# A change to a kernel

A Trainium2 kernel in Tile. Each change is traced through the code before it is run; then its result is given, and at the end why.

## The inputs

The reference program's inputs, by name, type and shape:

~~~text
x: float32 [32, 128, 2048]
cond_128: float32 [32, 128]
fside_S_0: float32 [128]
L0_cond_W0: float32 [128, 128]
L0_cond_b0: float32 [128]
L0_cond_W1: float32 [128, 128]
L0_cond_b1: float32 [128]
L0_cond_W2: float32 [128, 8]
L0_cond_b2: float32 [8]
L0_cond_weight: float32 [8, 128, 128, 1]
L0_cond_bias_k: float32 [8, 128]
L0_ffn_W: float32 [2048, 2048]
L0_ffn_bias: float32 [2048]
L0_ffn_A: float32 [16, 16, 2048]
L0_ffn_Bf: float32 [16, 2048, 16]
L0_ffn_coeffs: float32 [16]
L0_ffn_scales: float32 [16]
L1_cond_weight: float32 [128, 32, 9]
L1_cond_c_weight: float32 [128, 128]
L1_ffn_up: float32 [16, 128, 512]
L1_ffn_down: float32 [16, 512, 128]
L1_ffn_perm: int32 [2048]
~~~

## The kernel

This version passes the check below.

~~~python
from contextlib import ExitStack
import concourse.bass as bass
import concourse.tile as tile
from concourse import mybir
from concourse.masks import make_identity
from concourse._compat import with_exitstack
FP = mybir.dt.float32
I32 = mybir.dt.int32
AF = mybir.ActivationFunctionType
ALU = mybir.AluOpType
AX = mybir.AxisListType
PSUM = bass.MemoryType.PSUM
DRAM = bass.MemoryType.DRAM
P = 128
B = 32
L = 2048
QW = 512
KEXP = 8
GR = 4
GC = 32
TAPS = 9
NPH = 4
NK = 4
NM = QW // NK
NQ = QW // 2
NCH = L // P
NH = 16
MC = 4
GB = 4
NG = B // GB
GT = GB * P
SLOTS = 25
SMALLS = (
    ("cond", B), ("W0", P), ("b0", 1), ("W1", P), ("b1", 1), ("W2", KEXP), ("b2", KEXP),
    ("bias_k", KEXP), ("cw", GR * P), ("fside", GR),
)
ROUNDS = ("P1", "P2", "P6", "P7", "P5", "P3", "P4")
THIRD = ("P2", "P6", "P7", "P5", "P3")
SKIP = (("P2", 3),)
@with_exitstack
def adaln_ffn_kernel(
    ctx: ExitStack,
    tc: tile.TileContext,
    x: bass.AP,
    xT: bass.AP,
    smalls: bass.AP,
    mixT: bass.AP,
    WT: bass.AP,
    fbias: bass.AP,
    A: bass.AP,
    BfT: bass.AP,
    coeffs: bass.AP,
    toep: bass.AP,
    ffw: bass.AP,
    perm: bass.AP,
    out: bass.AP,
):
    nc = tc.nc
    dram = ctx.enter_context(tc.tile_pool(name="dram", bufs=1, space=DRAM))
    const = ctx.enter_context(tc.tile_pool(name="const", bufs=1))
    agp = ctx.enter_context(tc.tile_pool(name="agp", bufs=2))
    big = ctx.enter_context(tc.tile_pool(name="big", bufs=SLOTS))
    psum = ctx.enter_context(tc.tile_pool(name="psum", bufs=1, space=PSUM))
    banks = [psum.tile([P, QW], FP, name=f"bank{i}", tag=f"bank{i}") for i in range(8)]
    def slot(name, shape=(P, L)):
        return big.tile(list(shape), FP, name=name, tag="s")
    def bank():
        return banks.pop(0)
    def done(*ps):
        banks.extend(ps)
    def halves(t):
        return [t[:, r * NQ : (r + 1) * NQ] for r in range(2)]
    def scratch(name, shape=(P, L)):
        return dram.tile(list(shape), FP, name=name, tag=name)
    hx_d = [scratch(f"hx_d{g}", (L, 2, GT)) for g in range(NG)]
    wb_d = {
        (kh, oh, kc): scratch(f"wb_d{kh}{oh}{kc}")
        for kh in range(2) for oh in range(2) for kc in range(4)
    }
    t2_d = {kc: scratch(f"t2_d{kc}") for kc in range(4)}
    w1_d = scratch("w1_d", (1, L))
    red_d = scratch("red_d", (P, L // GC))
    tw_d = scratch("tw_d")
    te_d = scratch("te_d", (P, KEXP * P))
    ag_d = [scratch(f"ag_d{i}") for i in range(B // NCH)]
    part_d = {
        (n, g): scratch(f"{n}_d{g}")
        for n in ("s2", "p1", "u1", "u2", "u3", "c00", "c01", "c10", "c11")
        for g in range(NG)
    }
    ident = const.tile([B, B], FP, name="ident", tag="ident")
    make_identity(nc, ident)
    mix = const.tile([P, KEXP, P], FP, name="mix", tag="mix")
    att_bc = const.tile([P, B * KEXP], FP, name="att_bc", tag="att_bc")
    aggb = const.tile([P, B], FP, name="aggb", tag="aggb")
    ctxb = const.tile([P, GR, B], FP, name="ctxb", tag="ctxb")
    ctx34 = const.tile([P, GR, B], FP, name="ctx34", tag="ctx34")
    pos = const.tile([P, NH], I32, name="pos", tag="pos")
    row = const.tile([P, NH], I32, name="row", tag="row")
    orow = const.tile([P, NG, NH], I32, name="orow", tag="orow")
    wsc = const.tile([P, 2], FP, name="wsc", tag="wsc")
    cs = const.tile([P, 4], FP, name="cs", tag="cs")
    a_sb = [slot(f"a_sb{h}", (P, 4, 2, 2, P)) for h in range(2)]
    bf_sb = [slot(f"bf_sb{h}", (P, 2, 2, QW)) for h in range(2)]
    def a_load(h, k0, k1):
        nc.sync.dma_start(
            a_sb[h][:, k0:k1].rearrange("p k c t i -> p (k c t i)"),
            A[:, (4 * h + k0) * QW : (4 * h + k1) * QW],
        )
    def a_scale(h, k0, k1):
        for c in range(2):
            cols = a_sb[h][:, k0:k1, c]
            nc.vector.tensor_scalar(cols, cols, wsc[:, c : c + 1], None, ALU.mult)
    def b_load(h, q, o0=0, n=QW, eng=nc.sync):
        eng.dma_start(bf_sb[h][:, q, :, o0 : o0 + n], BfT[:, 2 * h + q, :, o0 : o0 + n])
    def warm_up():
        t = slot("warm", (P, QW))
        nc.vector.memset(t, 0.0)
        pw = bank()
        for n in (QW, QW, NQ):
            nc.tensor.matmul(pw[:, 0:n], lhsT=t[:, 0:P], rhs=t[:, 0:n], start=True, stop=True)
        done(pw)
    wsum = slot("wsum", (P, 2, 2, QW))
    def w_load(kh, oh, kc):
        t = slot(f"w_{kh}{oh}{kc}", (P, 2, 2, QW))
        nc.sync.dma_start(t.rearrange("p k o c -> p (k o c)"), WT[kh, oh, kc])
        return t
    def w_store(k, t):
        nc.gpsimd.dma_start(wb_d[k], t.rearrange("p k o c -> p (k o c)"))
    def w_make(k, t, between=lambda: None):
        kh, oh, kc = k
        for oi in range(2):
            for ki in range(2):
                pw = bank()
                n = QW // 2 if k == (0, 0, 0) and oi == 0 else QW
                for o0 in range(0, QW, n):
                    for c in range(2):
                        nc.tensor.matmul(
                            pw[:, o0 : o0 + n], lhsT=a_sb[kh][:, kc, c, ki],
                            rhs=bf_sb[oh][:, oi, c, o0 : o0 + n], start=(c == 0), stop=(c == 1),
                        )
                nc.vector.tensor_tensor(t[:, ki, oi], pw, t[:, ki, oi], ALU.add)
                done(pw)
                between()
        w_store(k, t)
    def a_combine(kh, tt):
        s = slot(f"sa_{kh}", (P, 4, 4, P))
        x11, x12, x21, x22 = (a_sb[kh][:, :, c, ki] for ki in range(2) for c in range(2))
        tt(s[:, 0], x21, x22, ALU.add)
        tt(s[:, 1], s[:, 0], x11, ALU.subtract)
        tt(s[:, 2], x11, x21, ALU.subtract)
        tt(s[:, 3], x12, s[:, 1], ALU.subtract)
        return {
            "P1": x11, "P2": x12, "P3": s[:, 3], "P4": x22,
            "P5": s[:, 0], "P6": s[:, 1], "P7": s[:, 2],
        }
    def b_combine(oh, tt):
        t = slot(f"tb_{oh}", (P, 4, QW))
        b11, b12, b21, b22 = (bf_sb[oh][:, oi, c] for c in range(2) for oi in range(2))
        parts = [
            (t[:, 0], b12, b11), (t[:, 1], b22, t[:, 0]), (t[:, 2], b22, b12), (t[:, 3], b21, t[:, 1])
        ]
        def part():
            if parts:
                tt(*parts.pop(0), ALU.subtract)
        return part, {
            "P1": b11, "P2": b21, "P3": b22, "P4": t[:, 3],
            "P5": t[:, 0], "P6": t[:, 1], "P7": t[:, 2],
        }
    def w_make_two(ks, ts, sa, tb):
        pxs, pys, pzs = ([bank() for _ in ks] for _ in range(3))
        def product(n, ps, first, last, ki, oi):
            for (_, _, kc), p, t in zip(ks, ps, ts):
                nc.tensor.matmul(
                    p, lhsT=sa[n][:, kc], rhs=tb[n], start=first, stop=last, skip_group_check=True
                )
                nc.vector.tensor_tensor(t[:, ki, oi], p, t[:, ki, oi], ALU.add)
        product("P1", pxs, True, False, 0, 0)
        product("P2", pzs, True, True, 0, 0)
        done(*pzs)
        product("P6", pxs, False, False, 0, 1)
        product("P5", pys, True, False, 1, 1)
        product("P7", pxs, False, False, 1, 1)
        product("P3", pys, False, True, 0, 1)
        done(*pys)
        product("P4", pxs, False, True, 1, 0)
        done(*pxs)
        for k, t in zip(ks, ts):
            w_store(k, t)
    def row_sums(oh, t):
        for ki in range(2):
            nc.vector.tensor_tensor(wsum[:, oh], wsum[:, oh], t[:, ki], ALU.add)
    def inner_weights(name, ts, between=lambda kc: None):
        t1, t2, t4 = (slot(f"{name}_t{k}", (P, 4, QW)) for k in (1, 2, 4))
        tt = nc.gpsimd.tensor_tensor
        for kc, t in enumerate(ts):
            between(kc)
            b11, b12, b21, b22 = (t[:, ki, oi] for ki in range(2) for oi in range(2))
            tt(t1[:, kc], b12, b11, ALU.subtract)
            tt(t2[:, kc], b22, t1[:, kc], ALU.subtract)
            tt(t4[:, kc], b21, t2[:, kc], ALU.subtract)
        for t in ts:
            tt(t[:, 0, 1], t[:, 1, 1], t[:, 0, 1], ALU.subtract)
        return {
            "t4": t4,
            "P1": [t[:, 0, 0] for t in ts], "P2": [t[:, 1, 0] for t in ts],
            "P3": [t[:, 1, 1] for t in ts], "P7": [t[:, 0, 1] for t in ts],
            "P4": [t4[:, kc] for kc in range(4)], "P5": [t1[:, kc] for kc in range(4)],
            "P6": [t2[:, kc] for kc in range(4)],
        }
    def x_load(g, tp, kh):
        t = slot(f"xt_{g}{tp}{kh}", (P, 2, 2, QW))
        nc.sync.dma_start(t.rearrange("p k s c -> p (k s c)"), xT[g, tp, kh])
        return t
    def part_load(n, g, shape=(P, 2, 2, QW)):
        t = slot(f"{n}_{g}", shape)
        nc.sync.dma_start(t.rearrange("p k s c -> p (k s c)"), part_d[n, g])
        return t
    def part_store(n, g, t, eng=nc.gpsimd):
        eng.dma_start(part_d[n, g], t.rearrange("p k s c -> p (k s c)"))
    def pieces(out, a, b, op):
        for i in range(2):
            for j in range(2):
                nc.gpsimd.tensor_tensor(out[:, i, j], a[:, i, j], b[:, i, j], op)
    def x_loads(r, g):
        return {
            "P1": lambda: [x_load(g, 0, 0)],
            "P2": lambda: [x_load(g, 0, 1)],
            "P6": lambda: [x_load(g, 1, 0), x_load(g, 1, 1), x_load(g, 0, 0)],
            "P7": lambda: [x_load(g, 0, 0), x_load(g, 1, 0)],
            "P5": lambda: [x_load(g, 1, 0), x_load(g, 1, 1)],
            "P4": lambda: [x_load(g, 1, 1)],
            "P3": lambda: [x_load(g, 0, 1), part_load("s2", g)],
        }[r]()
    def x_combine(r, g, ts):
        a = ts[0]
        tt = nc.gpsimd.tensor_tensor
        if r == "P6":
            b, a, c = ts
            pieces(b, b, a, ALU.add)
            pieces(a, b, c, ALU.subtract)
            part_store("s2", g, a)
        if r in ("P7", "P5", "P3"):
            pieces(a, a, ts[1], ALU.add if r == "P5" else ALU.subtract)
        xa[steps.index((r, g))] = a
        s = slot(f"s_{r}{g}", (P, 4, QW))
        a11, a12, a21, a22 = a[:, 0, 0], a[:, 1, 0], a[:, 0, 1], a[:, 1, 1]
        tt(s[:, 0], a21, a22, ALU.add)
        tt(s[:, 1], s[:, 0], a11, ALU.subtract)
        tt(s[:, 2], a11, a21, ALU.subtract)
        tt(s[:, 3], a12, s[:, 1], ALU.subtract)
        return {
            "P1": a11, "P2": a12, "P3": s[:, 3], "P4": a22,
            "P5": s[:, 0], "P6": s[:, 1], "P7": s[:, 2],
        }
    xa = {}
    ADDED = {
        "P1": [(None, "p1")],
        "P2": [("p1", "c00")],
        "P6": [("p1", "u1")],
        "P7": [("u1", "u2")],
        "P5": [("u1", "u3"), ("u2", "c11")],
        "P4": [("u2", "c10")],
        "P3": [("u3", "c01")],
    }
    def multiply(r, g, lhs, rhs, olds, between):
        px, py, pz = bank(), bank(), bank()
        accs = olds if olds[0] is not None else [slot(f"m_{r}{g}", (P, 2, 2, QW))]
        fresh = set()
        def add(si, oi, ps):
            for acc in accs:
                to = acc[:, si, oi]
                if olds[0] is not None or (si, oi) in fresh:
                    nc.vector.tensor_tensor(to, ps, to, ALU.add)
                else:
                    nc.scalar.copy(to, ps)
            fresh.add((si, oi))
        def product(k, ps, first, last):
            for kc in range(4):
                nc.tensor.matmul(
                    ps, lhsT=lhs[k][:, bass.ts(kc, P)], rhs=rhs[k][kc],
                    start=first and kc == 0, stop=last and kc == 3, skip_group_check=True,
                )
        product("P1", px, True, False)
        add(0, 0, px)
        between(0)
        product("P2", pz, True, True)
        add(0, 0, pz)
        done(pz)
        between(1)
        product("P6", px, False, False)
        add(0, 1, px)
        between(2)
        product("P5", py, True, False)
        add(1, 1, py)
        between(3)
        product("P7", px, False, False)
        add(1, 1, px)
        between(4)
        product("P3", py, False, True)
        add(0, 1, py)
        done(py)
        between(5)
        product("P4", px, False, True)
        add(1, 0, px)
        done(px)
        for (_, new), acc in zip(ADDED[r], accs):
            part_store(new, g, acc, nc.sync)
    def third_weights(name, rhs):
        others, quarters = [], []
        for i, k in enumerate(("P2", "P4")):
            t = slot(f"{name}_q{i}", (P, 4, 2, NQ))
            q = {"P1": [], "P2": [], "P3": [], "P4": [], "P5": [], "P6": [], "P7": []}
            for kc in range(2):
                (r11, r12), (r21, r22) = (halves(rhs[k][2 * h + kc]) for h in range(2))
                for n, r in zip(q, (r11, r21, r22, t[:, 3, kc], t[:, 0, kc], t[:, 1, kc], t[:, 2, kc])):
                    q[n].append(r)
                if i == 0:
                    tt = nc.gpsimd.tensor_tensor
                    tt(t[:, 0, kc], r12, r11, ALU.subtract)
                    tt(t[:, 1, kc], r22, t[:, 0, kc], ALU.subtract)
                    others.append((t[:, 2, kc], r22, r12))
                    others.append((t[:, 3, kc], r21, t[:, 1, kc]))
            quarters.append(q)
        for op in others:
            nc.gpsimd.tensor_tensor(*op, ALU.subtract)
        (r11, r12), (r21, r22) = (
            [rhs["t4"][:, 2 * h : 2 * h + 2, n * NQ : (n + 1) * NQ] for n in range(2)]
            for h in range(2)
        )
        ops = [
            (t[:, 0], r12, r11), (t[:, 1], r22, t[:, 0]), (t[:, 2], r22, r12), (t[:, 3], r21, t[:, 1])
        ]
        return quarters, ops
    def in_pair(r, g):
        return r in THIRD and (r, g // 2) not in SKIP
    def third_inputs(i, eng):
        (x11, x12), (x21, x22) = (
            [xa[n][:, 1, :, h * NQ : (h + 1) * NQ] for h in range(2)] for n in (i, i + 1)
        )
        tt = eng.tensor_tensor
        t = slot(f"sq_{i}", (P, 4, 2, NQ))
        tt(t[:, 0], x21, x22, ALU.add)
        tt(t[:, 1], t[:, 0], x11, ALU.subtract)
        tt(t[:, 2], x11, x21, ALU.subtract)
        tt(t[:, 3], x12, t[:, 1], ALU.subtract)
        return {
            "P1": x11, "P2": x12, "P3": t[:, 3], "P4": x22,
            "P5": t[:, 0], "P6": t[:, 1], "P7": t[:, 2],
        }
    def multiply_third(r, g, lhs, rhs, olds, between, quarters, sq):
        px, py = bank(), bank()
        if sq:
            qx, qy, qz = bank(), bank(), bank()
            both = [held.pop(), olds]
        def add(si, oi, ps):
            for acc in olds:
                nc.vector.tensor_tensor(acc[:, si, oi], ps, acc[:, si, oi], ALU.add)
        def product(k, ps, first, last):
            for kc in range(4):
                nc.tensor.matmul(
                    ps, lhsT=lhs[k][:, bass.ts(kc, P)], rhs=rhs[k][kc],
                    start=first and kc == 0, stop=last and kc == 3, skip_group_check=True,
                )
        def quarter(k, ps, first, last, *to):
            if not sq:
                return
            for i, out in enumerate(halves(ps)):
                for kc in range(2):
                    nc.tensor.matmul(
                        out, lhsT=sq[k][:, i, bass.ts(kc, P)], rhs=quarters[i][k][kc],
                        start=first and i == 0 and kc == 0, stop=last and i == 1 and kc == 1,
                        skip_group_check=True,
                    )
            for b, h in to:
                for acc in both[b]:
                    part = acc[:, :, 0, h * NQ : (h + 1) * NQ]
                    nc.vector.tensor_tensor(
                        part, ps.rearrange("p (s n) -> p s n", s=2), part, ALU.add
                    )
        product("P1", px, True, False)
        add(0, 0, px)
        between(0)
        quarter("P1", qx if sq else None, True, False, (0, 0))
        quarter("P2", qz if sq else None, True, True, (0, 0))
        if sq:
            done(qz)
        product("P5", py, True, False)
        add(1, 1, py)
        between(1)
        quarter("P6", qx if sq else None, False, False, (0, 1))
        quarter("P5", qy if sq else None, True, False, (1, 1))
        product("P6", px, False, False)
        add(0, 1, px)
        between(2)
        quarter("P7", qx if sq else None, False, False, (1, 1))
        quarter("P3", qy if sq else None, False, True, (0, 1))
        if sq:
            done(qy)
        product("P3", py, False, True)
        add(0, 1, py)
        done(py)
        between(3)
        quarter("P4", qx if sq else None, False, True, (1, 0))
        if sq:
            done(qx)
        product("P7", px, False, True)
        add(1, 1, px)
        add(1, 0, px)
        done(px)
        between(4)
        between(5)
        if not sq:
            held.append(olds)
            return
        for b, accs in enumerate(both):
            for (_, new), acc in zip(ADDED[r], accs):
                part_store(new, g - 1 + b, acc, nc.sync)
    held = []
    def outer_weights(r, kc):
        def get(d):
            t = slot(f"wo_{r}{kc}", (P, 2, 2, QW))
            nc.sync.dma_start(t.rearrange("p k o c -> p (k o c)"), d)
            return t
        def w(kh, oh):
            return wb_d[kh, oh, kc]
        srcs = {
            "P6": [w(1, 1), w(0, 1), w(0, 0)],
            "P7": [w(1, 1), w(0, 1)],
            "P5": [w(0, 1), w(0, 0)],
            "P4": [w(1, 0), t2_d[kc]],
            "P3": [w(1, 1)],
        }[r]
        ts = [get(d) for d in srcs]
        def combine():
            if len(ts) > 1:
                pieces(ts[0], ts[0], ts[1], ALU.subtract)
            if len(ts) > 2:
                pieces(ts[0], ts[0], ts[2], ALU.add)
                nc.gpsimd.dma_start(t2_d[kc], ts[0].rearrange("p k o c -> p (k o c)"))
            return ts[0]
        return combine
    ags = {}
    late, ins, pms, xgs, x1ts, va, vb, hts, open_ = {}, {}, {}, {}, {}, {}, {}, {}, {}
    def mixed_kernel(b, ks):
        if ks[0] == 0:
            ags[b] = agp.tile([P, P], FP, name=f"ags_{b}", tag="ag")
        ag = ags[b]
        for k in ks:
            att = att_bc[:, b * KEXP + k : b * KEXP + k + 1]
            if k == 0:
                nc.vector.tensor_scalar(ag, mix[:, 0], att, None, ALU.mult)
            else:
                nc.vector.scalar_tensor_tensor(ag, mix[:, k], att, ag, ALU.mult, ALU.add)
        if ks[-1] == KEXP - 1:
            nc.scalar.dma_start(ag_d[b // NCH][:, bass.ts(b % NCH, P)], ags.pop(b))
    def mix_loads(b):
        g, tp, s = b // GB, b % GB // 2, b % 2
        ag = agp.tile([P, P], FP, name=f"agl_{b}", tag="ag")
        nc.sync.dma_start(ag, ag_d[b // NCH][:, bass.ts(b % NCH, P)])
        u = slot(f"u_{b}", (P, NPH, QW))
        for oh in range(2):
            nc.sync.dma_start(
                u[:, 2 * oh : 2 * oh + 2].rearrange("p o c -> p (o c)"),
                part_d[f"c{tp}{oh}", g][:, s * 1024 : (s + 1) * 1024],
            )
        xt = slot(f"x_{b}", (P, NPH, QW))
        nc.sync.dma_start(xt.rearrange("p f n -> p (f n)"), x[b])
        ins[b] = u, xt, ag
    def mix_bias(b):
        xt = ins[b][1]
        for f in range(NPH):
            nc.gpsimd.tensor_tensor(xt[:, f], xt[:, f], late["fb"][:, f], ALU.add)
    def mix_begin(b):
        pms[b] = [bank() for f in range(NPH)]
        for f, pm in enumerate(pms[b]):
            nc.scalar.mul(pm, late["w1"][:, f], aggb[:, b : b + 1])
    def mix_work(b):
        u, xt, ag = ins.pop(b)
        c, j = divmod(b, 2)
        if j == 0:
            xgs[c] = [slot(f"xg_{c}_{i}", (P, 2, 2, QW)) for i in range(2)]
        for f, pm in enumerate(pms.pop(b)):
            nc.tensor.matmul(
                pm, lhsT=ag, rhs=u[:, f], start=False, stop=True, skip_group_check=True
            )
            nc.vector.tensor_tensor(xt[:, f], pm, xt[:, f], ALU.add)
            done(pm)
            for i in range(2):
                nc.sync.dma_start(
                    xgs[c][i][f * GC : (f + 1) * GC, :, j], xt[i * 2 * GC : (i + 1) * 2 * GC, f]
                )
    def store(c, o, h, t):
        g, j = c // 2, c % 2
        nc.sync.dma_start(
            hx_d[g][:, o, j * 2 * P : (j + 1) * 2 * P].rearrange(
                "(p h s) t -> p h s t", h=2, s=2 * NM // GC
            )[:, h],
            t.rearrange("p k s j r c -> p (k s) (j r c)"),
        )
    def rows_tile(name):
        return slot(name, (P, 2, NM // GC, 2, GR, GC))
    def rows(t, k, i, v):
        for r in range(2):
            nc.vector.transpose(
                t[:, k, :, :, 2 * i + r].rearrange("p s j c -> p j s c"),
                v[:, r].rearrange("p j (s c) -> p j s c", c=GC),
            )
    def residual_rows(c, j, h):
        if j == 0:
            x1ts[c, h] = rows_tile(f"x1t_{c}{h}")
        t = x1ts[c, h]
        for k in range(2):
            for i in range(2):
                n0 = (2 * h + k) * NM
                nc.vector.transpose(
                    t[:, k, :, j, 2 * i : 2 * i + 2].rearrange("p s r c -> p r s c"),
                    xgs[c][i][:, :, j, n0 : n0 + NM].rearrange("p r (s c) -> p r s c", c=GC),
                )
        if j == 1:
            store(c, 1, h, x1ts.pop((c, h)))
    def conv_inputs(c, i, part):
        xg = xgs[c][i].rearrange("p r j n -> p (r j) n")
        d = [xg[:, :, k * NM : (k + 1) * NM] for k in range(NK)]
        tt, stt = nc.vector.tensor_tensor, nc.vector.scalar_tensor_tensor
        low, high = xg[:, :, 0 : 2 * NM], xg[:, :, 2 * NM : 4 * NM]
        if i == 0 and part == 0:
            vb[c] = slot(f"vb_{c}", (P, 2, 2, 4 * NM))
        if part < 2:
            if part == 0:
                va[c, i] = slot(f"va_{c}{i}", (P, 4, 4 * NM))
            v = [va[c, i][:, q].rearrange("p (r m) -> p r m", r=4) for q in range(4)]
            oes = [
                vb[c][:, h].rearrange("p q (r m) -> p (q r m)", r=4).rearrange(
                    "p (r k m) -> p r (k m)", r=4, k=2
                )
                for h in (1 - i, i)
            ]
            (o0, e0), (o1, e1) = ((t[:, :, 0:NM], t[:, :, NM : 2 * NM]) for t in oes)
            if part == 0:
                stt(oes[0], low, -4.0, high, ALU.mult, ALU.add)
                tt(v[0], e0, o0, ALU.add)
                tt(oes[1], high, low, ALU.subtract)
                stt(v[2], o1, 2.0, e1, ALU.mult, ALU.add)
            else:
                tt(v[1], e0, o0, ALU.subtract)
                stt(v[3], o1, -2.0, e1, ALU.mult, ALU.add)
        else:
            v0, v5 = (vb[c][:, i, q].rearrange("p (r m) -> p r m", r=4) for q in range(2))
            stt(v0, d[1], -5.0, d[3], ALU.mult, ALU.add)
            stt(v5, d[2], -1.25, d[0], ALU.mult, ALU.add)
            w0, w5 = v0[:, :, 1:NM], v5[:, :, 0 : NM - 1]
            stt(w0, d[3][:, :, 0 : NM - 1], 4.0, w0, ALU.mult, ALU.add)
            stt(w5, d[0][:, :, 1:NM], 0.25, w5, ALU.mult, ALU.add)
    def conv_product(ps, k, i, v, first, last):
        for r, (out, rhs) in enumerate(zip(halves(ps), halves(v))):
            w = late["tw"][:, k - 1] if 1 <= k <= 4 else late["te"][:, k // 5]
            nc.tensor.matmul(
                out, lhsT=w[:, 2 * i + r], rhs=rhs,
                start=first and r == 0, stop=last and r == 1, skip_group_check=True,
            )
    def biased(out, ps, c, i, bias, scale):
        for r in range(2):
            for j in range(2):
                part = slice((2 * r + j) * NM, (2 * r + j + 1) * NM)
                b = 2 * c + j
                nc.scalar.activation(
                    out[:, part], ps[:, part], AF.Identity,
                    bias=bias[:, 2 * i + r, b : b + 1], scale=scale,
                )
    def conv_tile(c, i, name):
        return agp.tile([P, QW], FP, name=f"{name}_{c}{i}", tag=name, bufs=1)
    def conv_begin(c, i):
        px, py = bank(), bank()
        v = va[c, i]
        conv_product(px, 1, i, v[:, 0], True, False)
        conv_product(py, 3, i, v[:, 2], True, False)
        q, s = conv_tile(c, i, "cq"), conv_tile(c, i, "cs")
        biased(q, px, c, i, ctxb, 2.0)
        nc.scalar.mul(s, py, 2.0)
        open_[c, i] = px, py, q, s
    def conv_middle(c, i):
        px, py, q, s = open_[c, i]
        v = va[c, i]
        conv_product(px, 2, i, v[:, 1], False, False)
        conv_product(py, 4, i, v[:, 3], False, True)
        r = conv_tile(c, i, "cr")
        biased(r, py, c, i, ctxb, 2.0)
        nc.vector.tensor_tensor(q, q, px, ALU.subtract)
        nc.vector.tensor_tensor(s, s, py, ALU.subtract)
        nc.vector.tensor_tensor(v[:, 2], px, r, ALU.add)
        done(py)
        open_[c, i] = px, q, s, r
    def conv_end(c, i):
        px, q, s, r = open_.pop((c, i))
        y = va[c, i]
        pd = bank()
        conv_product(pd, 5, i, vb[c][:, i, 1], True, True)
        conv_product(px, 0, i, vb[c][:, i, 0], False, True)
        stt = nc.vector.scalar_tensor_tensor
        nc.vector.tensor_tensor(y[:, 1], q, s, ALU.add)
        stt(q, s, 4.0, q, ALU.mult, ALU.add)
        nc.vector.tensor_tensor(y[:, 3], pd, q, ALU.add)
        biased(y[:, 0], px, c, i, ctx34, 1.0)
        done(pd, px)
        stt(y[:, 0], r, 0.25, y[:, 0], ALU.mult, ALU.add)
    def conv_rows(c, i):
        if i == 0:
            hts[c] = [rows_tile(f"ht_{c}{h}") for h in range(2)]
        y = va.pop((c, i))
        for k in (1, 2, 3, 0):
            rows(hts[c][k // 2], k % 2, i, y[:, k].rearrange("p (r j m) -> p r j m", r=2, j=2))
        if i == 1:
            for h, t in enumerate(hts.pop(c)):
                store(c, 0, h, t)
    def stage(k, f):
        for c in range(B // 2):
            n = k - (8 * c - 21)
            if -2 <= n <= 9:
                f(c, n)
    def stage_first(c, n):
        if n in (-2, 1):
            mix_loads(2 * c + (n == 1))
        if n in (-1, 2):
            mix_bias(2 * c + (n == 2))
    def stage_second(c, n):
        if n in (6, 9):
            conv_middle(c, int(n == 9))
        if n in (5, 8):
            conv_inputs(c, int(n == 8), 1)
        if n in (0, 2):
            mix_begin(2 * c + n // 2)
    def stage_third(k):
        stage(k, third_products)
        stage(k, third_rest)
    def third_products(c, n):
        if n in (5, 8):
            conv_begin(c, int(n == 8))
        if n in (6, 9):
            conv_end(c, int(n == 9))
        if n in (0, 2):
            mix_work(2 * c + n // 2)
    def third_rest(c, n):
        if n in (6, 9):
            conv_rows(c, int(n == 9))
        if n == 3:
            residual_rows(c, 0, 0)
            residual_rows(c, 0, 1)
        if n in (4, 5, 7, 8):
            conv_inputs(c, int(n > 5), 2 * (n in (5, 8)))
        if n in (4, 5):
            residual_rows(c, 1, n - 4)
        if n == 8:
            xgs.pop(c)
    ws = []
    t_ring, gl_ring = [], []
    def rings():
        for i in range(3):
            t = slot(f"t_{i}", (P, 2, 2, GT))
            t_ring.extend(t[:, j] for j in range(2))
        for i in range(2):
            t = slot(f"gl_{i}", (P, MC, GT))
            gl_ring.extend(t[:, m] for m in range(MC))
    def gather(g, h, t):
        nc.gpsimd.indirect_dma_start(
            out=t.rearrange("p k t -> p (k t)"), out_offset=None,
            in_=hx_d[g].rearrange("l k t -> l (k t)"),
            in_offset=bass.IndirectOffsetOnAxis(ap=row[:, h : h + 1], axis=0),
        )
    def gather_two(k):
        for i in range(2):
            ts[k + i] = t_ring.pop(0)
            gather(*heads[k + i], ts[k + i])
    def ffn_up(g, h, t):
        gl = [gl_ring.pop(0) for m in range(MC)]
        w = ws[h // 2][:, h % 2]
        for m in range(MC):
            pu = bank()
            nc.tensor.matmul(
                pu, lhsT=w[:, m * P : (m + 1) * P], rhs=t[:, 0], start=True, stop=True
            )
            nc.scalar.activation(gl[m], pu, AF.Gelu)
            done(pu)
        return gl
    def ffn_down(g, h, gl, t):
        pd = bank()
        w = ws[h // 2][:, h % 2]
        for m in range(MC):
            nc.tensor.matmul(
                pd, lhsT=w[:, (MC + m) * P : (MC + m + 1) * P], rhs=gl[m],
                start=(m == 0), stop=(m == MC - 1),
            )
        gl_ring.extend(gl)
        nc.vector.tensor_tensor(t[:, 1], pd, t[:, 1], ALU.add)
        done(pd)
        nc.gpsimd.indirect_dma_start(
            out=out, out_offset=bass.IndirectOffsetOnAxis(ap=orow[:, g, h : h + 1], axis=0),
            in_=t[:, 1], in_offset=None,
        )
        t_ring.append(t)
    def pair(k):
        t = slot(f"ws{k}", (P, 2, 8 * P))
        nc.sync.dma_start(t.rearrange("p h w -> p (h w)"), ffw[k])
        ws.append(t)
    def late_loads():
        late["tw"] = slot("tw_l", (P, 4, GR, P))
        nc.sync.dma_start(late["tw"].rearrange("p k r c -> p (k r c)"), tw_d)
        late["w1"] = slot("w1", (P, NPH, QW))
        nc.sync.dma_start(late["w1"].rearrange("p f n -> p (f n)"), w1_d.to_broadcast([P, L]))
        late["fb"] = slot("fb", (P, NPH, QW))
        nc.sync.dma_start(
            late["fb"].rearrange("p f n -> p (f n)"), fbias.to_broadcast([P, L])
        )
    def small():
        sm = slot("small")
        used = [0]
        def take(rows, cols):
            used[0] += cols
            return sm[0:rows, used[0] - cols : used[0]]
        cond_s, w0, b0s, w1, b1s, w2, b2s, bk, cw, fb = (take(P, n) for _, n in SMALLS)
        nc.scalar.dma_start(sm[:, 0 : used[0]], smalls)
        nc.scalar.dma_start(pos, perm)
        nc.scalar.dma_start(mix, mixT)
        h0, h1 = take(P, B), take(P, B)
        lg, ex, att = (take(B, KEXP) for _ in range(3))
        mx, su, rs = (take(B, 1) for _ in range(3))
        adiag = take(B, B * KEXP)
        ones = take(P, P)
        nc.gpsimd.memset(ones, 1.0)
        yield
        p0 = bank()
        nc.tensor.matmul(p0[:, :B], lhsT=w0, rhs=cond_s, start=True, stop=True)
        nc.scalar.activation(h0, p0[:, :B], AF.Gelu, bias=b0s)
        done(p0)
        yield
        p1 = bank()
        nc.tensor.matmul(p1[:, :B], lhsT=w1, rhs=h0, start=True, stop=True)
        nc.scalar.activation(h1, p1[:, :B], AF.Gelu, bias=b1s)
        done(p1)
        yield
        p2 = bank()
        nc.tensor.matmul(p2[:B, :KEXP], lhsT=h1, rhs=w2, start=True, stop=True)
        nc.vector.tensor_tensor(lg, p2[:B, :KEXP], b2s[0:B], ALU.add)
        done(p2)
        nc.vector.tensor_reduce(mx, lg, AX.X, ALU.max)
        nc.vector.tensor_scalar(lg, lg, mx, None, ALU.subtract)
        nc.scalar.activation(ex, lg, AF.Exp)
        nc.vector.tensor_reduce(su, ex, AX.X, ALU.add)
        nc.vector.reciprocal(rs, su)
        nc.vector.tensor_scalar(att, ex, rs, None, ALU.mult)
        nc.vector.tensor_tensor(
            adiag.rearrange("b (c k) -> b c k", k=KEXP),
            ident.unsqueeze(2).to_broadcast([B, B, KEXP]),
            att.unsqueeze(1).to_broadcast([B, B, KEXP]),
            ALU.mult,
        )
        yield
        p3 = bank()
        nc.tensor.matmul(p3[:, : B * KEXP], lhsT=ones[0:B], rhs=adiag, start=True, stop=True)
        nc.vector.tensor_copy(att_bc, p3[:, : B * KEXP])
        done(p3)
        ab = att_bc.rearrange("p (b k) -> p b k", k=KEXP)
        nc.vector.tensor_scalar(aggb, ab[:, :, 0], bk[:, 0:1], None, ALU.mult)
        for k in range(1, KEXP):
            nc.vector.scalar_tensor_tensor(
                aggb, ab[:, :, k], bk[:, k : k + 1], aggb, ALU.mult, ALU.add
            )
        yield
        for r in range(GR):
            p4 = bank()
            nc.tensor.matmul(
                p4[:, :B], lhsT=cw[:, r * P : (r + 1) * P], rhs=cond_s, start=True, stop=True
            )
            nc.vector.tensor_scalar(ctxb[:, r], p4[:, :B], fb[:, r : r + 1], None, ALU.add)
            done(p4)
        nc.vector.tensor_scalar(ctx34, ctxb, 0.75, None, ALU.mult)
        yield
        nc.vector.tensor_scalar(row, pos, 3, 9, ALU.bitwise_and, ALU.logical_shift_left)
        nc.vector.tensor_scalar(
            orow[:, 0], pos, 0x1FC, None, ALU.bitwise_and
        )
        nc.vector.tensor_scalar(orow[:, 1], pos, 9, None, ALU.logical_shift_right)
        nc.vector.tensor_tensor(row, row, orow[:, 0], ALU.add)
        nc.vector.tensor_tensor(row, row, orow[:, 1], ALU.add)
        for g in range(NG):
            nc.vector.tensor_scalar(orow[:, g], pos, g * L, None, ALU.add)
        yield
        while len(made) < 16:
            yield
        wsq = slot("wsq", (P, NPH, 16, GC))
        red, four = take(P, 4 * 16), take(GC, 4 * 4 * 16)
        col, line = take(GC, 4 * 16), take(GC, 4 * 16)
        for o in range(NPH):
            nc.vector.transpose(wsq[:, o].rearrange("p j c -> p (j c)"), wsum[:, o // 2, o % 2])
            nc.vector.tensor_reduce(red[:, o * 16 : (o + 1) * 16], wsq[:, o], AX.X, ALU.add)
        yield
        nc.scalar.dma_start(red_d, red)
        yield
        nc.scalar.dma_start(
            four.rearrange("c (g j) -> c g j", g=4), red_d.rearrange("(g c) j -> c g j", g=4)
        )
        yield
        nc.vector.tensor_reduce(col, four.rearrange("c (g j) -> c j g", g=4), AX.X, ALU.add)
        nc.vector.transpose(line, col)
        yield
        nc.scalar.dma_start(
            w1_d.rearrange("u (h j c) -> (u j) h c", h=2, c=GC),
            line.rearrange("j (h c) -> j h c", c=GC),
        )
        yield
        tw, t1 = slot("tw", (P, 4, GR, P)), slot("t1", (P, 4, GR, P))
        nc.sync.dma_start(t1[:, 0:3], toep)
        yield
        yield
        T0, T1, T2 = (t1[:, i] for i in range(3))
        stt = nc.vector.scalar_tensor_tensor
        nc.vector.tensor_tensor(tw[:, 1], T0, T2, ALU.add)
        nc.scalar.mul(tw[:, 1], tw[:, 1], -1 / 6)
        yield
        stt(tw[:, 0], T1, -1 / 6, tw[:, 1], ALU.mult, ALU.add)
        stt(tw[:, 1], T1, 1 / 6, tw[:, 1], ALU.mult, ALU.add)
        yield
        stt(tw[:, 3], T2, 4.0, T0, ALU.mult, ALU.add)
        nc.scalar.mul(tw[:, 3], tw[:, 3], 1 / 12)
        yield
        stt(tw[:, 2], T1, 1 / 6, tw[:, 3], ALU.mult, ALU.add)
        stt(tw[:, 3], T1, -1 / 6, tw[:, 3], ALU.mult, ALU.add)
        nc.sync.dma_start(tw_d, tw.rearrange("p k r c -> p (k r c)"))
        yield
        nc.scalar.mul(T0, T0, 0.25)
        nc.scalar.mul(T1, T2, 4.0)
        nc.sync.dma_start(te_d, t1[:, 0:2].rearrange("p k r c -> p (k r c)"))
        yield
    ctx.enter_context(tc.manual_schedule())
    made = []
    blocks = [
        (kh, oh, kc) for kh, oh in ((0, 0), (0, 1), (1, 1), (1, 0)) for kc in range(4)
    ]
    steps = [(r, g) for r in ROUNDS for g in range(NG)]
    warm_up()
    nc.scalar.dma_start(cs, coeffs)
    nc.vector.tensor_tensor(wsc, cs[:, 0:2], cs[:, 2:4], ALU.mult)
    a_load(0, 0, 1)
    a_scale(0, 0, 1)
    b_load(0, 0, 0, QW // 2, nc.scalar)
    b_load(0, 0, QW // 2, QW // 2)
    b_load(0, 1)
    a_load(0, 1, 4)
    a_scale(0, 1, 4)
    wt = {k: w_load(*k) for k in blocks[0:2]}
    for q in range(2):
        b_load(1, q)
    wt[blocks[2]] = w_load(*blocks[2])
    xs = {0: [x_load(0, 0, 0)]}
    wt[blocks[3]] = w_load(*blocks[3])
    for k in blocks[4:6]:
        wt[k] = w_load(*k)
    nc.gpsimd.memset(wsum, 0.0)
    lhs, sa, tb = {}, {}, {}
    sa[0] = a_combine(0, nc.gpsimd.tensor_tensor)
    first = [wt.pop(k) for k in blocks[0:4]]
    part, tb[1] = b_combine(1, nc.vector.tensor_tensor)
    def make_first(kc):
        t = first[kc]
        if kc == 3:
            w_make(blocks[kc], t, part)
        else:
            w_make(blocks[kc], t)
        made.append(blocks[kc])
        if kc == 2:
            lhs[0] = x_combine(*steps[0], xs.pop(0))
        nc.gpsimd.tensor_tensor(wsum[:, 0, 1], wsum[:, 0, 1], t[:, 0, 1], ALU.add)
    rhs = inner_weights("P1", first, make_first)
    a_load(1, 0, 4)
    unsummed, unsummed_first = [], list(first)
    olds = {}
    chain = small()
    nxt, waiting, ts = {}, {}, {}
    heads = [(g, h) for g in range(NG) for h in range(NH)]
    def olds_load(i):
        r, g = steps[i]
        olds[i] = [old and part_load(old, g) for old, _ in ADDED[r]]
    for i, (r, g) in enumerate(steps):
        ri = i // NG
        last_round = ri + 1 == len(ROUNDS)
        if i + 1 < len(steps):
            if i + 1 not in xs:
                xs[i + 1] = x_loads(*steps[i + 1])
            if not last_round:
                lhs[i + 1] = x_combine(*steps[i + 1], xs.pop(i + 1))
                if r in THIRD and g == 0:
                    quarters, quarter_ops = third_weights(r, rhs)
                if in_pair(r, g) and g % 2 == 0 and g > 0 and r != "P6":
                    sq = third_inputs(i, nc.gpsimd)
        if i == 0:
            olds_load(0)
        if i + 1 < len(steps) and not last_round:
            olds_load(i + 1)
        ahead = i + 2 < len(steps) and ri > 0 and not last_round
        if ahead and steps[i + 2][0] != "P6":
            xs[i + 2] = x_loads(*steps[i + 2])
        if g == NG - (1 if ri else 2) and ri < len(ROUNDS) - 1:
            nxt = inner_weights(ROUNDS[ri + 1], [nxt[kc] for kc in range(4)])
        if ri == 0:
            ks = blocks[4 + 2 * g : 6 + 2 * g]
            if ks:
                two = [wt.pop(k) for k in ks]
                w_make_two(ks, two, sa[ks[0][0]], tb[ks[0][1]])
                made.extend(ks)
                if g == 1:
                    a_scale(1, 0, 4)
                    sa[1] = a_combine(1, nc.gpsimd.tensor_tensor)
                if g == 3:
                    part, tb[0] = b_combine(0, nc.gpsimd.tensor_tensor)
                    for _ in range(4):
                        part()
                for k, t in zip(ks, two):
                    unsummed.append((k[1], t))
                    if k[:2] == (1, 0):
                        nxt[k[2]] = t
        elif ri + 1 < len(ROUNDS):
            for k, combine in waiting.items():
                nxt[k] = combine()
            waiting = {}
            if 2 <= g < 6:
                waiting[g - 2] = outer_weights(ROUNDS[ri + 1], g - 2)
        if last_round and g == 0:
            late_loads()
        if last_round and g == 2:
            late["te"] = mix.rearrange("p (k r) c -> p k r c", k=2)
            nc.sync.dma_start(mix.rearrange("p k c -> p (k c)"), te_d)
        k0 = 3 * (g - NG)
        if last_round:
            stage(k0, stage_first)
        def between(j):
            b = (ri - 1) * (NG - 2) + g + 1 if ri > 0 else g - (NG - 2)
            if (g in range(1, NG - 1) if ri > 0 else g >= NG - 2) and b < B and j < KEXP // 2:
                mixed_kernel(b, (2 * j, 2 * j + 1))
            if ri == 0 and j == 2:
                for k in blocks[6 + 2 * g : 8 + 2 * g]:
                    wt[k] = w_load(*k)
            if r in THIRD and j < 4 and quarter_ops:
                nc.vector.tensor_tensor(*quarter_ops.pop(0), ALU.subtract)
            if j == 3 and ahead and steps[i + 2][0] == "P6":
                xs[i + 2] = x_loads(*steps[i + 2])
            if ri == 0 and j in (1, 3) and unsummed:
                row_sums(*unsummed.pop())
            if ri == 0 and j == 5 and unsummed_first:
                t = unsummed_first.pop(0)
                tt = nc.vector.tensor_tensor
                tt(wsum[:, 0, 0], wsum[:, 0, 0], t[:, 0, 0], ALU.add)
                tt(wsum[:, 0], wsum[:, 0], t[:, 1], ALU.add)
            if last_round:
                if j == 3 and i + 1 < len(steps):
                    lhs[i + 1] = x_combine(*steps[i + 1], xs.pop(i + 1))
                    olds_load(i + 1)
                if j == 4 and i + 2 < len(steps):
                    xs[i + 2] = x_loads(*steps[i + 2])
                if j in (2, 4):
                    stage(k0 + j // 2, stage_first)
                if j % 2:
                    stage_third(k0 + j // 2)
                else:
                    stage(k0 + j // 2, stage_second)
        if in_pair(r, g):
            multiply_third(
                r, g, lhs.pop(i), rhs, olds.pop(i), between, quarters, sq if g % 2 else None
            )
        else:
            multiply(r, g, lhs.pop(i), rhs, olds.pop(i), between)
        xa.pop(i - 1, None)
        if in_pair(r, g) and g % 2 == 0 and (g == 0 or r == "P6"):
            sq = third_inputs(i, nc.vector)
        next(chain, None)
        if i > 5:
            next(chain, None)
        if last_round and g >= 6:
            pair(g - 6)
        if last_round and g == 7:
            rings()
            gather_two(0)
        if g == NG - 1 and ri + 1 < len(ROUNDS):
            rhs = nxt
            nxt = {}
    before = None
    for k, (g, h) in enumerate(heads):
        if k % 2 == 0 and k + 2 < len(heads):
            gather_two(k + 2)
        stage(k, stage_first)
        if k % 2 == 0 and k // 2 + 2 < NH // 2:
            pair(k // 2 + 2)
        t = ts.pop(k)
        gl = ffn_up(g, h, t)
        stage(k, stage_second)
        if before is not None:
            ffn_down(*before)
        stage_third(k)
        before = (g, h, gl, t)
    ffn_down(*before)
def kernel(**inputs):
    import numpy as np
    import concourse.bacc as bacc
    from concourse.bass_utils import run_bass_kernel_spmd
    a = {k: np.asarray(v) for k, v in inputs.items()}
    order = np.arange(L).reshape(NM, NK, NPH).transpose(2, 1, 0).ravel()
    chan = np.arange(P).reshape(2, 2, GC).transpose(0, 2, 1).ravel()
    cw = a["L1_cond_weight"].reshape(GR, GC, GC, TAPS)
    toep = np.zeros((NPH, GC, 3, GR, NPH, GC), cw.dtype)
    for i in range(NPH):
        for j in range(NPH):
            for s in range(3):
                k = NPH * (s - 1) + i - j + TAPS // 2
                if 0 <= k < TAPS:
                    toep[i, :, s, :, j, :] = cw[:, :, :, k].transpose(2, 0, 1)
    A = a["L0_ffn_A"].reshape(2, P, 2, 2, 4, P)
    BfT = a["L0_ffn_Bf"].transpose(0, 2, 1).reshape(2, P, L)
    WT = a["L0_ffn_W"].T[:, order].reshape(2, 2, 4, P, 2, 2, QW)
    xT = a["x"].reshape(NG, 2, 2, P, 2, 2, 4, P)
    down = a["L1_ffn_down"].reshape(NH, MC, P, P).transpose(0, 2, 1, 3).reshape(NH, P, MC * P)
    ffw = np.concatenate([a["L1_ffn_up"], down], axis=2)
    cw1 = a["L1_cond_c_weight"].T.reshape(P, GR, 1, GC)
    smalls = {
        "cond": a["cond_128"].T,
        "W0": a["L0_cond_W0"],
        "b0": a["L0_cond_b0"],
        "W1": a["L0_cond_W1"],
        "b1": a["L0_cond_b1"],
        "W2": a["L0_cond_W2"],
        "b2": np.tile(a["L0_cond_b2"], (P, 1)),
        "bias_k": a["L0_cond_bias_k"].T[chan],
        "cw": np.tile(cw1, (1, 1, NPH, 1)),
        "fside": np.tile(a["fside_S_0"].reshape(GR, GC).T, (NPH, 1)),
    }
    laid = {
        "x": a["x"][:, chan][:, :, order],
        "xT": xT.transpose(0, 1, 4, 7, 5, 2, 6, 3).reshape(NG, 2, 2, P, L),
        "smalls": np.concatenate([smalls[n].reshape(P, w) for n, w in SMALLS], axis=1),
        "mixT": a["L0_cond_weight"][..., 0].transpose(2, 0, 1)[:, :, chan],
        "WT": WT.transpose(0, 4, 2, 3, 1, 5, 6).reshape(2, 2, 4, P, L),
        "fbias": a["L0_ffn_bias"].reshape(1, L)[:, order],
        "A": A.transpose(1, 2, 4, 0, 3, 5).reshape(P, 2 * L),
        "BfT": BfT[:, :, order].reshape(2, P, 4, QW).transpose(1, 2, 0, 3),
        "coeffs": np.concatenate(
            [np.repeat(a[f"L0_ffn_{n}"], 16).reshape(2, P).T for n in ("coeffs", "scales")], axis=1
        ),
        "toep": toep.reshape(P, 3, GR, P),
        "ffw": ffw.reshape(NH // 2, 2, P, 8 * P).transpose(0, 2, 1, 3).reshape(NH // 2, P, L),
        "perm": a["L1_ffn_perm"].reshape(NH, P).T,
    }
    nc = bacc.Bacc("TRN2", target_bir_lowering=False, num_devices=1, dynamic_dma_scratch_size=8192)
    arrays, args = {}, []
    for name, v in laid.items():
        v = np.ascontiguousarray(v)
        arrays[f"in_{name}"] = v
        args.append(
            nc.dram_tensor(f"in_{name}", v.shape, mybir.dt.from_np(v.dtype), kind="ExternalInput").ap()
        )
    args.append(nc.dram_tensor("out_0", (NG * L, GT), FP, kind="ExternalOutput").ap())
    with tile.TileContext(nc) as tc:
        adaln_ffn_kernel(tc, *args)
    r = run_bass_kernel_spmd(nc, [arrays], core_ids=[0])
    o = r.results[0]["out_0"].reshape(NG, L, GB, P)
    return np.ascontiguousarray(o.transpose(0, 2, 3, 1)).reshape(B, P, L)
~~~

## The check

Each version is built for the chip and then run in the instruction-level simulator with its race detector on. The run must end, and the outputs must be finite and agree with the reference within bounds. A version can fail by a data race, a semaphore race, a deadlock, NaN or inf, wrong values, a read of memory that it has not written, or a refusal by the build. The simulator fills memory that was never written with NaN and refuses most reads of bytes that still belong to an earlier tile. Tile gives a tile its slot at its first write; tiles of one tag take their slots in the order in which the code first writes them, while other ready work may be reordered; a deadlock over slots is found when the kernel is built.

## Change 1, to the kernel above

~~~diff
--- before.py
+++ after.py
@@ -35,8 +35,11 @@
     ("bias_k", KEXP), ("cw", GR * P), ("fside", GR),
 )
 ROUNDS = ("P1", "P2", "P6", "P7", "P5", "P3", "P4")
-THIRD = ("P2", "P6", "P7", "P5", "P3")
-SKIP = (("P2", 3),)
+PAIRS = {
+    "P1": (3,), "P2": (0, 1, 2), "P6": (0, 1, 2, 3), "P7": (0, 1, 2, 3),
+    "P5": (0, 1, 2, 3), "P3": (0, 1, 2, 3), "P4": (0, 1),
+}
+ENDS = ("P1", "P4")
 @with_exitstack
 def adaln_ffn_kernel(
     ctx: ExitStack,
@@ -333,7 +336,7 @@
         ]
         return quarters, ops
     def in_pair(r, g):
-        return r in THIRD and (r, g // 2) not in SKIP
+        return g // 2 in PAIRS[r]
     def third_inputs(i, eng):
         (x11, x12), (x21, x22) = (
             [xa[n][:, 1, :, h * NQ : (h + 1) * NQ] for h in range(2)] for n in (i, i + 1)
@@ -350,21 +353,29 @@
         }
     def multiply_third(r, g, lhs, rhs, olds, between, quarters, sq):
         px, py = bank(), bank()
+        accs = olds if olds[0] is not None else [slot(f"m_{r}{g}", (P, 2, 2, QW))]
+        fresh = set()
         if sq:
-            qx, qy, qz = bank(), bank(), bank()
-            both = [held.pop(), olds]
+            both = [held.pop(), accs]
         def add(si, oi, ps):
-            for acc in olds:
-                nc.vector.tensor_tensor(acc[:, si, oi], ps, acc[:, si, oi], ALU.add)
+            for acc in accs:
+                to = acc[:, si, oi]
+                if olds[0] is not None or (si, oi) in fresh:
+                    nc.vector.tensor_tensor(to, ps, to, ALU.add)
+                else:
+                    nc.scalar.copy(to, ps)
+            fresh.add((si, oi))
         def product(k, ps, first, last):
             for kc in range(4):
                 nc.tensor.matmul(
                     ps, lhsT=lhs[k][:, bass.ts(kc, P)], rhs=rhs[k][kc],
                     start=first and kc == 0, stop=last and kc == 3, skip_group_check=True,
                 )
-        def quarter(k, ps, first, last, *to):
-            if not sq:
-                return
+        def quarter(k, to):
+            if k in ("P1", "P5", "P2"):
+                qs[k] = bank()
+            ps = qs[{"P6": "P1", "P7": "P1", "P4": "P1", "P3": "P5"}.get(k, k)]
+            first, last = k in ("P1", "P2", "P5"), k in ("P2", "P3", "P4")
             for i, out in enumerate(halves(ps)):
                 for kc in range(2):
                     nc.tensor.matmul(
@@ -372,46 +383,53 @@
                         start=first and i == 0 and kc == 0, stop=last and i == 1 and kc == 1,
                         skip_group_check=True,
                     )
-            for b, h in to:
-                for acc in both[b]:
-                    part = acc[:, :, 0, h * NQ : (h + 1) * NQ]
-                    nc.vector.tensor_tensor(
-                        part, ps.rearrange("p (s n) -> p s n", s=2), part, ALU.add
-                    )
+            b, h = to
+            for acc in both[b]:
+                part = acc[:, :, 0, h * NQ : (h + 1) * NQ]
+                nc.vector.tensor_tensor(
+                    part, ps.rearrange("p (s n) -> p s n", s=2), part, ALU.add
+                )
+            if last:
+                done(ps)
+        qs = {}
+        turns = [
+            (("P1", (0, 0)), ("P2", (0, 0))), (("P6", (0, 1)), ("P5", (1, 1))),
+            (("P7", (1, 1)), ("P3", (0, 1))), (("P4", (1, 0)),),
+        ]
+        def turn(n, now):
+            if sq and now:
+                for k, to in turns[n]:
+                    quarter(k, to)
+        early = r not in ENDS
         product("P1", px, True, False)
         add(0, 0, px)
         between(0)
-        quarter("P1", qx if sq else None, True, False, (0, 0))
-        quarter("P2", qz if sq else None, True, True, (0, 0))
-        if sq:
-            done(qz)
+        turn(0, early)
         product("P5", py, True, False)
         add(1, 1, py)
         between(1)
-        quarter("P6", qx if sq else None, False, False, (0, 1))
-        quarter("P5", qy if sq else None, True, False, (1, 1))
+        turn(1, early)
         product("P6", px, False, False)
         add(0, 1, px)
         between(2)
-        quarter("P7", qx if sq else None, False, False, (1, 1))
-        quarter("P3", qy if sq else None, False, True, (0, 1))
-        if sq:
-            done(qy)
+        turn(2, early)
         product("P3", py, False, True)
         add(0, 1, py)
         done(py)
         between(3)
-        quarter("P4", qx if sq else None, False, True, (1, 0))
-        if sq:
-            done(qx)
+        turn(3, early)
         product("P7", px, False, True)
         add(1, 1, px)
         add(1, 0, px)
         done(px)
+        turn(0, not early)
         between(4)
+        turn(1, not early)
+        turn(2, not early)
         between(5)
+        turn(3, not early)
         if not sq:
-            held.append(olds)
+            held.append(accs)
             return
         for b, accs in enumerate(both):
             for (_, new), acc in zip(ADDED[r], accs):
@@ -875,7 +893,7 @@
     unsummed, unsummed_first = [], list(first)
     olds = {}
     chain = small()
-    nxt, waiting, ts = {}, {}, {}
+    nxt, waiting, ts, quarter_ops = {}, {}, {}, []
     heads = [(g, h) for g in range(NG) for h in range(NH)]
     def olds_load(i):
         r, g = steps[i]
@@ -888,7 +906,7 @@
                 xs[i + 1] = x_loads(*steps[i + 1])
             if not last_round:
                 lhs[i + 1] = x_combine(*steps[i + 1], xs.pop(i + 1))
-                if r in THIRD and g == 0:
+                if g == 2 * PAIRS[r][0]:
                     quarters, quarter_ops = third_weights(r, rhs)
                 if in_pair(r, g) and g % 2 == 0 and g > 0 and r != "P6":
                     sq = third_inputs(i, nc.gpsimd)
@@ -925,6 +943,7 @@
             if 2 <= g < 6:
                 waiting[g - 2] = outer_weights(ROUNDS[ri + 1], g - 2)
         if last_round and g == 0:
+            quarters, quarter_ops = third_weights(r, rhs)
             late_loads()
         if last_round and g == 2:
             late["te"] = mix.rearrange("p (k r) c -> p k r c", k=2)
@@ -939,7 +958,7 @@
             if ri == 0 and j == 2:
                 for k in blocks[6 + 2 * g : 8 + 2 * g]:
                     wt[k] = w_load(*k)
-            if r in THIRD and j < 4 and quarter_ops:
+            if j < 4 and quarter_ops:
                 nc.vector.tensor_tensor(*quarter_ops.pop(0), ALU.subtract)
             if j == 3 and ahead and steps[i + 2][0] == "P6":
                 xs[i + 2] = x_loads(*steps[i + 2])
@@ -969,8 +988,8 @@
         else:
             multiply(r, g, lhs.pop(i), rhs, olds.pop(i), between)
         xa.pop(i - 1, None)
-        if in_pair(r, g) and g % 2 == 0 and (g == 0 or r == "P6"):
-            sq = third_inputs(i, nc.vector)
+        if in_pair(r, g) and g % 2 == 0 and (g == 0 or r == "P6" or last_round):
+            sq = third_inputs(i, nc.gpsimd if last_round else nc.vector)
         next(chain, None)
         if i > 5:
             next(chain, None)
~~~

### Trace

1. The hunks, in order.
- Constants: `THIRD` and `SKIP` become `PAIRS` and `ENDS`. New paired steps are P1 with g = 6, 7 and P4 with g = 0..3. P2 keeps g = 0..5.
- `in_pair` reads `PAIRS[r]`.
- `multiply_third`: `accs` may be a fresh slot `m_{r}{g}` (tag "s"), first written by `nc.scalar.copy`. The quarter banks are taken inside `quarter`. For r in `ENDS` the quarters run after the last product.
- `quarter_ops` starts as `[]`.
- `third_weights` is called at `g == 2 * PAIRS[r][0]`, and at `last_round and g == 0`.
- `between` pops `quarter_ops` in any round.
- `third_inputs` is called after the multiply in the last round, on GpSimd.

2. Fresh accumulator, P1, g = 6 (i = 6). `olds_load` gives `[None]`, so `accs` is a new slot.
- `add(0, 0, px)` copies, `add(1, 1, py)` copies, `add(0, 1, px)` after P6 copies.
- `add(0, 1, py)` adds, `add(1, 1, px)` adds, `add(1, 0, px)` copies.
All four quadrants are written by the end, and `held.append(accs)` keeps the list. At g = 7 the quarters add into `acc[:, :, 0, ...]`, which covers (0,0) and (1,0) of `both[1]`. Is (1,0) written by then? `early` is False for P1, so `turn(0, not early)` follows `add(1, 0, px)`. No unwritten read, and the copy cannot wipe a quarter sum.

3. Values. In `multiply`, (0,0) gets P1 + P2 and (1,0) gets px after P4, which is P1+P6+P7+P4. In `multiply_third`, (0,0) gets P1 and (1,0) gets P1+P6+P7, and the quarters supply P2 and P4. `halves(ps)` i = 0 (P2) lands on s = 0 and i = 1 (P4) on s = 1. The bank map in `quarter` is P1, P6, P7, P4 on `qs["P1"]`, P5, P3 on `qs["P5"]`, and P2 alone. `first` holds for P1, P2, P5 and `last` for P2, P3, P4, the same as the removed flags. The targets in `turns` equal the old `to` arguments. `start` is set only at `i == 0 and kc == 0`. The Trainium skill, page "PSUM — Partial Sum Buffer", states that this clears the bits of the whole bank, so half 1 overwrites on its first matmul. The sums agree.

4. `xa` and `sq`.
- i = 6: `lhs[7] = x_combine` fills `xa[7]`. `xa[6]` was filled at i = 5, and only `xa.pop(4)` ran then. `third_inputs(6, nc.gpsimd)` fires because g = 6 > 0 and r != "P6". The later vector call does not fire, since g != 0.
- Last round: i = 48 is (P4, 0). `xa[48]` comes from i = 47, and `xa[49]` from `between(3)` of i = 48. After the multiply `xa.pop(47)` runs, then `third_inputs(48)`. At i = 50 the same holds for 50 and 51.
For P4, `a = ts[0]` is the loaded `x_load(g, 1, 1)` and `x_combine` only reads it. All operands are SBUF, so GpSimd may run them.

5. `third_weights` for P1 at i = 6. `rhs` is still the P1 dictionary, as `rhs = nxt` happens at g = 7. It reads `rhs["P2"]` = `t[:, 1, 0]` of `first`, and `t4`. `inner_weights` overwrites only `t[:, 0, 1]`. The four `quarter_ops` are popped at j = 0..3 of i = 6, before the quarters of i = 7. `nxt = inner_weights("P2", ...)` at the same step works on other tiles. For P4, `rhs` was set at i = 47, and the ops drain in j = 0..3 of i = 48. The condition `g == 2 * PAIRS[r][0]` sits under `not last_round`, so it is not called twice.

6. PSUM banks: 8 in the list, and `banks.pop(0)` fails at build if empty.
- Middle rounds: px, py, then `qs` P1, P2 (freed), P5: at most 4 held, fewer than the old 5.
- i = 7: `w_make_two` gets `blocks[18:20]`, empty. `small` is past its bank users, which end at the fifth `next` (i = 4).
- Last round: `n = k - (8c - 21)`, `k0 = 3(g - 8)`. `between(j)` uses k = k0 + j//2, with even j calling `stage_second` and odd j `stage_third`.
- g = 0: k = -24..-22, c = 0 has n = -3..-1, no banks.
- g = 1: k = -21, -20, -19, n = 0, 1, 2. `between(0)` runs `mix_begin(0)`: px, py + 4 = 6. `between(1)` runs `mix_work`, back to 2. px and py are done before `turn(0)`, which holds `qs["P1"]` (P2 freed). `between(4)` runs `mix_begin(1)`: 5. `turn(1)` adds P5: 6. `turn(2)` frees it, `between(5)` frees four, `turn(3)` frees P1.
- g = 2: n = 3, 4, 5. `between(5)` runs `conv_begin`, which keeps 2.
- g = 3: c = 0 has n = 6, 7, 8. Held 2 + px, py = 4. `conv_middle` frees one, `conv_end` takes `pd` (4) and frees two. `between(5)`: `qs["P1"]` + `conv_begin(0, 1)` = 3. c = 1 has n = -2..0, so `between(4)` runs `mix_begin(2)`: 1 + 4, P5 makes 6. In `between(5)`, c = 0 takes 2 first: 1 + 4 + 2 = 7, correcting the 3 above. The peak at g = 3 is 7.
No pop meets an empty list.

7. Slots of tag "s", `SLOTS = 25`. A tile lives from first write to last access in program order. Round P1, i = 6:
- Long-lived: `small` (1), `wsum` (2), `first` ×4 (6), P1 t1, t2, t4 (9), `nxt` ×4 (13).
- `sa_1`, `tb_0`, `a_sb[1]`, `bf_sb[0]` were last read by `w_make_two` at g = 5 (`blocks[14:16]`), so they are free.
- x6, s6, x7, s7 (17); q0 (18); sq (19).
- `olds_load(7)` loads nothing. `inner_weights("P2")` adds 3 (22). q1 at `between(0)` and `m_P16` give 24.
- The two `unsummed` tiles are among `nxt`.
After i = 6, s6 is free, and x6 stays for `sq` x11: 23. At i = 7, x8 and s8 give 25. `olds_load(8)` loads `p1` (26) before the multiply, and `m_P17` is 27.

8. Can something free a slot before `p1_0`? `wsum` is read by `small` only at its seventh `next`. The yields are at i = 0..5 (six), then i = 6 runs two more: the sixth section (`row`) ends call 7 and `wsq` runs in call 8. Counting again: call 1 loads, 2 h0, 3 h1, 4 att, 5 aggb, 6 ctxb (i = 5), 7 row, 8 wsq (i = 6, `len(made)` = 16). So `wsum` is freed at the end of i = 6 and `wsq` is short-lived. The count becomes 22 after i = 6, 24 with x8 and s8, 25 with `p1_0`, and 26 with `m_P17`.
Are any of the 25 freed before `m_P17` is written by `add(0, 0, px)`? `first` t[0..3] are read by P1, P3, P7 and by the P2 quarters until `turn`. t2 is read by P6, t1 by P5. t4 is read only through `quarters[1]` r11, r21, r22, late. x7 and s7 are read by the products; x6 and x7 also through `sq`. `small`, `nxt` ×4, the P2 t ×3, x8, s8 and `p1_0` serve later steps. q0, q1, sq and `m_P16` wait for the quarters. That is 4+3+2+1+1+4+3+3+3+1 = 25.

9. Is a cycle forced? t1 is freed by the P5 matmuls, which write py and need no new slot. They follow P1 in TensorE order but do not wait for the copy of px, as py is another bank. `product("P5")` therefore completes, and t1 is released, giving `m_P17` its slot. The copy of px then runs, and P6, which must wait for it, proceeds. `between(0)` only queues VectorE work on tag "ag". No tile of tag "s" is written next until `tw`/`t1` of `small`, several calls later. The shortage resolves.

10. Last round, g = 1..3. New residents are q0, q1, sq, the held acc and a longer-lived x tile: about 5. At g = 3: rhs 7, `tw`, `w1`, `fb` (10), q0, q1, sq (13), held, olds, x2, x3, s3 (18), x4 (19), xg ×2, vb, va (23), u and x of `mix_loads(2)` (25). `conv_rows` at `between(1)` writes ht ×2 (27). P1 and P5 done free t1 only (26); va(0,0) is read by `rows` into ht. P6 frees t2 but waits on PE behind `conv_end` only; VectorE `rows` for k = 1 needs ht0 (t1's slot), k = 2 needs ht1, from t2 after P6, whose px was already added. That passes. `between(2)` loads nothing (`mix_loads(3)` at n = 1 falls later, g = 4). `between(3)` needs s4, `olds` u2, va(0,1): va(0,0) is free, s3 is held until P7 has read it; x1t tiles were stored at g = 2. The margin here is zero to one slot.

11. Weighing. Values, banks and first writes close. The riskiest access is the quarter add into fresh `m_P17`, closed by `turn(0, not early)` after `add(1, 0, px)`. The slot count touches 25 in both end rounds without a cycle shown, so a build deadlock remains possible but is not established. The forecast is a pass.

Verdict before the run: it passes the check (chance of passing: 57 in 100).

### Result

The version deadlocked.

~~~text
DeadlockException: Deadlock detected!
Tile ht_01_4604 (needed by I-4607, InstStreamTranspose from kernel.py::523) is waiting for a slot of tag 's' of pool 'big' (bufs=25); all of that tag's slots are held by P4_q0_4282, P4_q1_4287, P4_t1_4200, P4_t2_4201, P4_t4_4202, fb_4296, ht_00_4603, s_P43_4509, sq_50_4557, tw_l_4292, u2_2_4407, u2_3_4514, u_2_4564, va_00_4517, vb_0_4516, w1_4294, wo_P40_3837, wo_P41_3896, wo_P42_3997, wo_P43_4056, x_2_4567, xg_0_1_4368, xt_211_4342, xt_311_4425, xt_411_4533.
If the tiles on a line above must be live at the same time, raise bufs= for their tag or give some of them another tag.
  line 1078, in kernel: with tile.TileContext(nc) as tc:
~~~

## Trying a fix

The message says `ht_01` waits on TensorE-independent transposes while 25 tiles hold tag "s". Step 10 counted 27 there but freed `P4_t1` and `P4_t2` after one product; `rhs` serves g = 4..7, so both stay, as the list shows. At g = 3 `conv_rows(0, 0)` in `between(1)` writes `ht_00`, the 25th, then `ht_01`. `va_00` ends only with the later transposes into those tiles. Putting "P4" in `ENDS` sets the quarters after P7, so `P4_q0`, `P4_q1`, `sq_50`, `xt_211` and `xt_311` cannot end before `ht_01`. Later lines reach 29 at the `xg_1` tiles, so one freed slot is too few. P4 adds into loaded tiles, so its quarters may all run before `between(1)`, freeing those five; P1's fresh accumulator still needs the late order.

~~~diff
--- before.py
+++ after.py
@@ -40,5 +40,5 @@
     "P5": (0, 1, 2, 3), "P3": (0, 1, 2, 3), "P4": (0, 1),
 }
-ENDS = ("P1", "P4")
+ENDS = ("P1",)
 @with_exitstack
 def adaln_ffn_kernel(
@@ -401,4 +401,6 @@
                 for k, to in turns[n]:
                     quarter(k, to)
+        if r == "P4":
+            turns = [sum(turns, ()), (), (), ()]
         early = r not in ENDS
         product("P1", px, True, False)
~~~

At g = 3 the live count at `ht_01` falls from 26 to 21. It then runs 20, 23 with `s_P44`, `u2_4` and `va_01`, and exactly 25 when `mix_work(2)` writes both `xg_1` tiles; after the step the set matches the earlier kernel. Banks are tight at g = 1: px, py, four of `mix_begin`, two quarter banks make 8, and no pop meets an empty list. Both margins are zero but closed, so a pass is likely. Chance of passing: 85 in 100.

The patched version passed the check.

The run confirms that the build orders all instructions with both P4 pairs kept, on the simulator only, not on a chip. The patch cures the fault, but the run does not prove that both edits are needed. With the first edit alone, `turn(0, early)` would free `xt_211` before `between(1)`: 25 tiles at `ht_01`, then 26 at `va_01`. The run does not test that order.

Two statements above need correcting. The message says that `ht_01` waits for a slot; the transpose is the instruction that needs it, and its input `va_00` comes from matmul results. The count of 29 is one too many: before the `xg_1` tiles, `turn(0, not early)` has freed `xt_211` and `turn(2, not early)` has freed `sq_50`, so the count there is 28, as it is at `va_01`.

In change 1 P4's quarters stood after its last product; the patch runs them as one block after product P1.

## Why change 1 failed

The rule is that a slot of tag "s" comes back only after its tile's last access. With `"P4"` in `ENDS`, no quarter runs before `between(1)`, so the pair g = 2, 3 in `"P4": (0, 1)` adds two quarter weights, a combined input, a held accumulator and a longer-lived input across `conv_rows`: 26 tiles at `ht_01` in place of 21. In the original kernel P4 was never paired, so the same `conv_rows` had room.

On a chip. The build stops while the instructions are being ordered, so no program exists and nothing reaches a chip.

The trace in hindsight. Step 10 reached the place and closed it wrongly. It took the product just read for the last reader of a weight tile without checking the loop: `rhs = nxt` runs only at `g == NG - 1`, and not at all in the last round. "That passes" and the forecast of step 11 therefore had no ground. The margin of zero to one slot in step 10 and "touches 25" in step 11 are wrong too: step 8 had already counted 26, and round P4 goes up to 28 in program order.

Its count also listed two `xg` tiles; `xg_0_0` was already free, so the figure at `ht_01` is 24 + 2 = 26, not 27. Step 9's release of `t1` holds, because g = 7 is the last step of round P1, and the patched version keeps that pair. Three smaller slips did not touch the result: step 7 places two `unsummed` tiles among `nxt` at i = 6, though `between` has emptied that list by the end of i = 5, step 6 ends the bank users of `small` at the fifth `next`, while `p4` is taken in the sixth (i = 5), and step 9 says no tile of tag "s" is written until `tw`/`t1`, while i = 8 writes several before them.

To carry over. When a change keeps more tiles of one tag live inside a loop, count a tile as freed only at its last use over all remaining trips: weights shared by a whole round are released at the round's last step, not at the product that just read them.
